# A change to a kernel

A Trainium2 kernel in Tile for eight cores. Each change is traced through the code before it is run; then its result is given, and at the end why.

## The inputs

From the reference program:

~~~python
kernel_name = 'mk_sandwich_d1_jaxref_r4_856e08'
~~~

The reference program's inputs, by name, type and shape, before any split over the cores:

~~~text
L0_attn_hidden_states: bfloat16 [4, 1024, 512]
L0_attn_W_in: bfloat16 [512, 2048]
L0_attn_b_in: bfloat16 [2048]
L0_attn_conv_w: bfloat16 [4, 1024]
L0_attn_conv_b: bfloat16 [1024]
L0_attn_W_x: bfloat16 [1024, 160]
L0_attn_W_dt: bfloat16 [128, 1024]
L0_attn_b_dt: bfloat16 [1024]
L0_attn_W_out: bfloat16 [1024, 512]
L0_attn_b_out: bfloat16 [512]
L0_attn_a_log: bfloat16 [1024, 16]
L0_attn_d_param: bfloat16 [1024]
L0_ffn_SU_ug: bfloat16 [512]
L0_ffn_SU_dp: bfloat16 [2048]
L0_ffn_Wscale_ug: bfloat16 [4096]
L0_ffn_Wscale_dp: bfloat16 [512]
L0_ffn_W_up: bfloat16 [2048, 512]
L0_ffn_W_gate: bfloat16 [2048, 512]
L0_ffn_W_down: bfloat16 [512, 2048]
~~~

## The kernel

This version passes the check below.

~~~python
import numpy as np
import ml_dtypes
from concourse import mybir
import concourse.bass as bass
AF = mybir.ActivationFunctionType
ALU = mybir.AluOpType
BF = mybir.dt.bfloat16
F32 = mybir.dt.float32
G = [list(range(8))]
W8 = ("core_a", "core_b", "hbm")
EPS = 1e-5
def input_shard_spec():
    return {
        "L0_attn_conv_w": (None, W8),
        "L0_attn_conv_b": (W8,),
        "L0_attn_W_x": (W8, None),
        "L0_attn_W_dt": (None, W8),
        "L0_attn_b_dt": (W8,),
        "L0_attn_a_log": (W8, None),
        "L0_attn_d_param": (W8,),
        "L0_ffn_W_up": (W8, None),
        "L0_ffn_W_gate": (W8, None),
        "L0_ffn_W_down": (W8, None),
        "L0_ffn_Wscale_dp": (W8,),
    }
def _had(n):
    h = np.array([[1.0]], dtype=np.float32)
    while h.shape[0] < n:
        h = np.block([[h, h], [h, -h]])
    return h
def kernel(tc, ins, outs):
    nc = tc.nc
    out = outs[0]
    I = {k.split("_", 2)[2]: v for k, v in ins.items()}
    x = I["hidden_states"]
    consts = np.zeros((128, 320), dtype=np.float32)
    consts[:, 0:128] = np.eye(128)
    consts[:, 128:256] = _had(128)
    consts[np.arange(128), 256 + np.arange(128) % 64] = 1.0
    table = nc.inline_tensor(consts.astype(ml_dtypes.bfloat16), name="consts")
    H4 = _had(4)
    pid = nc.sync.partition_id()
    from contextlib import ExitStack
    with ExitStack() as es:
        cp = es.enter_context(tc.sbuf_pool(name="cp", bufs=1))
        wp = es.enter_context(tc.sbuf_pool(name="wp", bufs=2))
        psm = es.enter_context(tc.psum_pool(name="psm", bufs=2))
        psd = es.enter_context(tc.psum_pool(name="psd", bufs=2))
        psy = es.enter_context(tc.psum_pool(name="psy", bufs=1))
        dp = es.enter_context(tc.tile_pool(name="dp", bufs=2, space=bass.MemoryType.DRAM))
        def misc(name, dt=F32, n=512):
            return psm.tile([128, n], dt, name=name, tag="misc")
        cst = cp.tile([128, 320], BF, name="cst")
        nc.scalar.dma_start(out=cst[:], in_=table[:])
        ident, had, mask = cst[:, 0:128], cst[:, 128:256], cst[:, 256:320]
        xo = cp.tile([128, 4, 512], BF, name="xo")
        for b0, b1 in ((0, 1), (1, 4)):
            for h in range(2):
                nc.sync.dma_start(
                    out=xo[64 * h:64 * h + 64, b0:b1, :],
                    in_=x[b0:b1, bass.ds(pid * 64 + 512 * h, 64), :].rearrange("b q f -> q b f"),
                )
            if b0 == 0:
                wi = cp.tile([128, 4, 256], BF, name="wi")
                bi = cp.tile([128, 2], BF, name="bi")
                for g in range(2):
                    nc.sync.dma_start(
                        out=wi[:, :, 128 * g:128 * g + 128],
                        in_=I["W_in"][:, bass.ds(pid * 128 + 1024 * g, 128)].rearrange("(c p) d -> p c d", p=128),
                    )
                for g in range(2):
                    nc.sync.dma_start(out=bi[:, g:g + 1], in_=I["b_in"][bass.ds(pid * 128 + 1024 * g, 128)].rearrange("(p o) -> p o", o=1))
        vec = cp.tile([128, 7], BF, name="vec")
        nc.scalar.dma_start(out=vec[:, 0:4], in_=I["conv_w"][:, :].rearrange("k d -> d k"))
        for j, k in enumerate(("conv_b", "b_dt", "d_param")):
            nc.scalar.dma_start(out=vec[:, 4 + j:5 + j], in_=I[k][:].rearrange("(p o) -> p o", o=1))
        wx = cp.tile([128, 160], BF, name="wx")
        nc.scalar.dma_start(out=wx[:], in_=I["W_x"][:, :])
        wdt = cp.tile([128, 128], BF, name="wdt")
        nc.sync.dma_start(out=wdt[:], in_=I["W_dt"][:, :])
        alog = cp.tile([128, 16], BF, name="alog")
        nc.sync.dma_start(out=alog[:], in_=I["a_log"][:, :])
        wo = cp.tile([128, 8, 512], BF, name="wo")
        bo = cp.tile([1, 512], BF, name="bo")
        wuwd = wp.tile([128, 4096], BF, name="wuwd", tag="og", bufs=1)
        wu = wuwd[:, 0:2048].rearrange("p (i f) -> p i f", i=4)
        wdn = wuwd[0:64, 2048:4096]
        fv = cp.tile([128, 38], BF, name="fv")
        wsd = cp.tile([64, 1], BF, name="wsd")
        def late_loads_1():
            for g, k in enumerate(("W_up", "W_gate")):
                nc.sync.dma_start(out=wu[:, 2 * g:2 * g + 2, :], in_=I[k][:, :].rearrange("(i p) f -> p i f", p=128))
            nc.sync.dma_start(out=fv[:, 36:38], in_=I["Wscale_ug"][bass.ds(pid * 256 + 2048, 256)].rearrange("(c p) -> p c", p=128))
            nc.sync.dma_start(out=wdn, in_=I["W_down"][:, :])
            nc.sync.dma_start(out=wsd[:], in_=I["Wscale_dp"][:].rearrange("(p o) -> p o", o=1))
        def late_loads_2():
            nc.sync.dma_start(out=fv[:, 0:4], in_=I["SU_ug"][:].rearrange("(c p) -> p c", p=128))
            nc.sync.dma_start(out=fv[:, 4:20], in_=I["SU_dp"][:].rearrange("(c p) -> p c", p=128))
            nc.sync.dma_start(out=fv[:, 20:36], in_=I["Wscale_ug"][0:2048].rearrange("(c p) -> p c", p=128))
            nc.sync.dma_start(out=bo[:], in_=I["b_out"][:].rearrange("(o f) -> o f", o=1))
            for j in range(4):
                nc.sync.dma_start(out=wo[:, 2 * j:2 * j + 2, :], in_=I["W_out"][256 * j:256 * j + 256, :].rearrange("(c p) f -> p c f", p=128))
        nhalf = cp.tile([128, 4], F32, name="nhalf")
        nc.vector.memset(nhalf[:], -0.5)
        ones = cp.tile([1, 128], BF, name="ones")
        nc.vector.memset(ones[:], 1.0)
        hid = [cp.tile([128, 1027], BF, name=f"hid{i}") for i in range(2)]
        for hh in hid:
            nc.vector.memset(hh[:, 0:3], 0.0)
        pay = cp.tile([128, 256], BF, name="pay")
        nc.vector.memset(pay[:, 128:256], 0.0)
        vecf = cp.tile([128, 7], F32, name="vecf")
        diag = cp.tile([128, 5, 128], BF, name="diag")
        A = cp.tile([128, 16], F32, name="A")
        mean1 = cp.tile([128, 4], F32, name="mean1")
        nmean1 = cp.tile([128, 4], F32, name="nmean1")
        rstd1 = cp.tile([128, 4], F32, name="rstd1")
        S = {}
        W = {}
        def small(name, n=1):
            return wp.tile([128, n], F32, name=name, tag=name)
        def ln1_stats(b0, b1):
            v1 = small("v1", 4)
            for b in range(b0, b1):
                st = small("st", 6)
                mv = small("mv", 2)
                nc.vector.bn_stats(st[:], xo[:, b, :])
                nc.vector.bn_aggr(mv[:], st[:])
                nc.vector.tensor_copy(mean1[:, b:b + 1], mv[:, 0:1])
                nc.vector.tensor_scalar(v1[:, b:b + 1], mv[:, 1:2], EPS, None, ALU.add)
            nc.gpsimd.tensor_tensor(rstd1[:, b0:b1], v1[:, b0:b1], nhalf[:, b0:b1], ALU.pow)
            nc.vector.tensor_scalar(nmean1[:, b0:b1], mean1[:, b0:b1], -1.0, None, ALU.mult)
        def collective(key, outs_, sems=1):
            c = tc.collective(replica_groups=G, shared_outs=[t[:] for t in outs_], sems=sems, stream=key)
            S[key] = (c, c.__enter__())
            return S[key][1]
        def close(key):
            S.pop(key)[0].__exit__(None, None, None)
        def a_norm(b):
            xn = wp.tile([128, 512], BF, name="xn", tag="xn", bufs=1)
            nc.vector.tensor_scalar(xn[:], xo[:, b, :], mean1[:, b:b + 1], rstd1[:, b:b + 1], ALU.subtract, ALU.mult)
            pt = psm.tile([128, 4, 128], BF, name="pt", tag="misc")
            for c in range(4):
                nc.tensor.transpose(pt[:, c, :], xn[:, 128 * c:128 * c + 128], ident)
            xt = wp.tile([128, 4, 128], BF, name="xt", tag="xt", bufs=1)
            nc.scalar.copy(xt[:], pt[:])
            S["xt", b] = xt
        def c1_ready(b):
            S["xg", b] = wp.tile([128, 8, 4, 128], BF, name="xg", tag="xg", bufs=1)
            collective("c1", [S["xg", b]])
        def c1_go(b):
            cc, xg = S["c1"][1], S["xg", b]
            inc = cc.remote_dma_broadcast_einops(
                xg[:].rearrange("p r c q -> p r (c q)"), S.pop(("xt", b))[:].rearrange("p c q -> p (c q)"),
                remote_sem=cc.sems[0], repeat="R p f -> S p R f")
            cc.wait_inc(cc.sems[0], inc, acquire=[xg[:]])
            close("c1")
        def a_hid(b):
            hd, xg = hid[b % 2], S["xg", b]
            for h in range(2):
                if h:
                    yield 1
                ph = misc("ph")
                for c in range(4):
                    nc.tensor.matmul(ph[:].rearrange("p (r q) -> p r q", r=8), wi[:, c, 0:128],
                                     xg[:, :, c, 64 * h:64 * h + 64], start=c == 0, stop=c == 3)
                nc.scalar.activation(hd[:, 3 + 512 * h:515 + 512 * h], ph[:], AF.Identity, bias=bi[:, 0:1])
        def a_conv(b):
            hd = hid[b % 2]
            cv = S["cv", b] = wp.tile([128, 8, 2, 64], BF, name="cv", tag="cv")
            for h in range(2):
                pc = misc("pc")
                for k in range(4):
                    nc.tensor.matmul(pc[:], diag[:, k, :], hd[:, k + 512 * h:k + 512 * h + 512], start=k == 0, stop=k == 3)
                if h == 0:
                    yield 1
                nc.scalar.activation(cv[:, :, h, :], pc[:].rearrange("p (s q) -> p s q", s=8), AF.Silu, bias=vec[:, 4:5])
        def a_gate(b):
            xg = S.pop(("xg", b))
            sg = S["sg", b] = wp.tile([128, 1024], BF, name="sg", tag="sg")
            for h in range(2):
                pg = misc("pg")
                for c in range(4):
                    nc.tensor.matmul(pg[:].rearrange("p (r q) -> p r q", r=8), wi[:, c, 128:256],
                                     xg[:, :, c, 64 * h:64 * h + 64], start=c == 0, stop=c == 3)
                nc.scalar.activation(sg[:, 512 * h:512 * h + 512], pg[:], AF.Silu, bias=bi[:, 1:2])
        def a_xp(b):
            xp = S["xp", b] = wp.tile([128, 8, 160], BF, name="xp", tag="xp", bufs=1)
            cvr = S["cv", b][:].rearrange("p s h q -> p s (h q)")
            for s0, s1 in ((0, 3), (3, 6), (6, 8)):
                pp = misc("pp")
                for s in range(s0, s1):
                    nc.tensor.matmul(pp[:, 160 * (s - s0):160 * (s - s0) + 160], cvr[:, s, :], wx[:], start=True, stop=True)
                nc.scalar.copy(xp[:, s0:s1, :].rearrange("p s f -> p (s f)"), pp[:, 0:160 * (s1 - s0)])
        def c2_ready(b):
            S["xr", b] = wp.tile([128, 8, 160], BF, name="xr", tag="xr", bufs=1)
            collective("c2", [S["xr", b]])
        def c2_go(b):
            cc, xr = S["c2"][1], S["xr", b]
            inc = cc.remote_dma_broadcast_einops(xr[:], S.pop(("xp", b))[:], remote_sem=cc.sems[0], rearrange="R p S f -> S p R f")
            cc.wait_inc(cc.sems[0], inc, acquire=[xr[:]])
            close("c2")
        def a_red(b):
            xr = S.pop(("xr", b))
            pr = misc("pr")
            for r in range(8):
                nc.tensor.matmul(pr[:, 0:128], xr[:, r, 0:128], ident, start=r == 0, stop=r == 7)
            for r in range(8):
                nc.tensor.matmul(pr[0:16, 128:256], xr[:, r, 144:160], ident, start=r == 0, stop=r == 7)
            for r in range(8):
                nc.tensor.matmul(pr[:, 256:272], ident, xr[:, r, 128:144], start=r == 0, stop=r == 7)
            yield 1
            nc.scalar.copy(pay[:, 0:128], pr[:, 0:128])
            nc.scalar.copy(pay[0:16, 128:256], pr[0:16, 128:256])
            bd = S["bd", b] = wp.tile([128, 16, 64], BF, name="bd", tag="xp", bufs=1)
            nc.vector.tensor_tensor(bd[:], pr[:, 256:272, None].to_broadcast([128, 16, 64]),
                                    mask[:, None, :].to_broadcast([128, 16, 64]), ALU.mult)
        def c3_ready(b):
            S["pyg", b] = wp.tile([128, 8, 256], BF, name="pyg", tag="pyg", bufs=1)
            S["bdg", b] = [wp.tile([128, 8, 4, 64], BF, name="bdg", tag="bdg", bufs=6) for _ in range(4)]
            collective("c3", [S["pyg", b]] + S["bdg", b], sems=2)
        def c3_go(b):
            cc, pyg, bdg, bd = S["c3"][1], S["pyg", b], S["bdg", b], S.pop(("bd", b))
            i0 = cc.remote_dma_broadcast_einops(pyg[:], pay[:], remote_sem=cc.sems[0], repeat="R p f -> S p R f")
            i1 = [cc.remote_dma_broadcast_einops(
                bdg[j][:].rearrange("p r n t -> p r (n t)"), bd[:, 4 * j:4 * j + 4, :].rearrange("p n t -> p (n t)"),
                remote_sem=cc.sems[1], repeat="R p f -> S p R f") for j in range(4)]
            cc.wait_inc(cc.sems[0], i0, acquire=[pyg[:]])
            cc.wait_inc(cc.sems[1], sum(i1), acquire=[t[:] for t in bdg])
            close("c3")
        def a_cd(b):
            pyg = S["pyg", b]
            cd = S["cd", b] = dp.tile([16, 1024], BF, name="cd", tag="cd")
            for h in range(2):
                nc.sync.dma_start(
                    out=cd[:, 512 * h:512 * h + 512].rearrange("n (r q) -> n r q", r=8),
                    in_=pyg[0:16, :, 128 + 64 * h:192 + 64 * h])
        def a_cb(b, j):
            t = S["cb", b, j] = wp.tile([128, 2, 1024], BF, name="cb", tag="cb", bufs=4)
            nc.sync.dma_start(
                out=t[:].rearrange("p n t -> p (n t)"),
                in_=S["cd", b][2 * j:2 * j + 2, :].rearrange("n t -> (n t)").rearrange("(o f) -> o f", o=1).to_broadcast([128, 2048]))
        def a_delta(b):
            pyg = S["pyg", b]
            dl = S["dl", b] = wp.tile([128, 1024], F32, name="dl", tag="dl")
            for h in range(2):
                pd = misc("pd")
                nc.tensor.matmul(pd[:].rearrange("p (r q) -> p r q", r=8), wdt[:], pyg[:, :, 64 * h:64 * h + 64], start=True, stop=True)
                nc.scalar.activation(dl[:, 512 * h:512 * h + 512], pd[:], AF.Softplus, bias=vec[:, 5:6])
        def a_dx(b):
            dx = S["dx", b] = wp.tile([128, 8, 2, 64], BF, name="dx", tag="dx", bufs=1)
            nc.vector.tensor_tensor(dx[:].rearrange("p r h q -> p h r q"), S["dl", b][:].rearrange("p (h r q) -> p h r q", h=2, r=8),
                                    S["cv", b][:].rearrange("p r h q -> p h r q"), ALU.mult)
        def a_dxt(b):
            px = psm.tile([128, 8, 128], BF, name="px", tag="misc")
            dxr = S.pop(("dx", b))[:].rearrange("p r h q -> p r (h q)")
            for r in range(8):
                nc.tensor.transpose(px[:, r, :], dxr[:, r, :], ident)
            dxt = S["dxt", b] = wp.tile([128, 8, 128], BF, name="dxt", tag="dxt")
            nc.scalar.copy(dxt[:], px[:])
        def p_up_scale():
            wsg = cp.tile([128, 2], F32, name="wsg")
            nc.vector.tensor_scalar(wsg[:], fv[:, 36:38], float(512 ** -0.5), None, ALU.mult)
            for i in range(2):
                nc.vector.tensor_scalar(wu[:, 2 + i, :], wu[:, 2 + i, :], wsg[:, i:i + 1], None, ALU.mult)
        def p_up_t():
            wos = S["wos"] = wp.tile([128, 4, 2, 256], BF, name="wos", tag="act", bufs=2)
            for i in range(4):
                pw = psm.tile([128, 4, 128], BF, name="pw", tag="misc")
                for c in range(4):
                    nc.tensor.transpose(pw[:, c, :], wu[:, i, 128 * c:128 * c + 128], ident)
                nc.scalar.copy(wos[:, :, i // 2, 128 * (i % 2):128 * (i % 2) + 128], pw[:])
        def c6_ready():
            W["wug"] = cp.tile([128, 8, 4, 2, 256], BF, name="wug")
            collective("c6", [W["wug"]])
        def c6_go():
            cc, wug = S["c6"][1], W["wug"]
            inc = cc.remote_dma_broadcast_einops(
                wug[:].rearrange("p r c g i -> p r (c g i)"), S.pop("wos")[:].rearrange("p c g i -> p (c g i)"),
                remote_sem=cc.sems[0], repeat="R p f -> S p R f")
            cc.wait_inc(cc.sems[0], inc, acquire=[wug[:]])
            close("c6")
        def p_dn_scale():
            wsf = cp.tile([64, 1], F32, name="wsf")
            nc.vector.tensor_copy(wsf[:], wsd[:])
            nc.vector.tensor_scalar(wdn, wdn, wsf[:, 0:1], None, ALU.mult)
        def p_dn_t():
            pw = psm.tile([128, 16, 64], BF, name="pw2", tag="misc")
            for c in range(16):
                nc.tensor.transpose(pw[:, c, :], wdn[:, 128 * c:128 * c + 128], ident[0:64, 0:64])
            b0 = S["b0"] = wp.tile([128, 1024], F32, name="b0", tag="act", bufs=2)
            nc.scalar.copy(b0[:], pw[:].rearrange("p c o -> p (c o)"))
        def p_dn_fly(eng):
            b0 = S.pop("b0")
            b1 = wp.tile([128, 1024], F32, name="b1", tag="da", bufs=3)
            bb = S["bb"] = wp.tile([128, 1024], BF, name="bb", tag="fo", bufs=1)
            src, dst = b0, b1
            for s in range(4):
                hh = 64 << s
                d = bb if s == 3 else dst
                sv = src[:].rearrange("p (a two f) -> p a two f", two=2, f=hh)
                dv = d[:].rearrange("p (a two f) -> p a two f", two=2, f=hh)
                eng.tensor_tensor(dv[:, :, 0, :], sv[:, :, 0, :], sv[:, :, 1, :], ALU.add)
                eng.tensor_tensor(dv[:, :, 1, :], sv[:, :, 0, :], sv[:, :, 1, :], ALU.subtract)
                src, dst = d, src
        def p_dn_h():
            rsc = cp.tile([128, 16], F32, name="rsc")
            nc.vector.tensor_tensor(rsc[:], fv[:, 4:20], fv[:, 20:36], ALU.mult)
            nc.vector.tensor_scalar(rsc[:], rsc[:], float(2.0 ** -10), None, ALU.mult)
            wdo = S["wdo"] = wp.tile([128, 16, 64], BF, name="wdo", tag="x1", bufs=1)
            bb = S.pop("bb")
            for h in range(2):
                ph = misc("phd")
                nc.tensor.matmul(ph[:], had, bb[:, 512 * h:512 * h + 512], start=True, stop=True)
                nc.vector.tensor_tensor(wdo[:, 8 * h:8 * h + 8, :], ph[:].rearrange("p (c o) -> p c o", c=8),
                                        rsc[:, 8 * h:8 * h + 8, None].to_broadcast([128, 8, 64]), ALU.mult)
        def c7_ready():
            W["wdg"] = cp.tile([128, 8, 16, 64], BF, name="wdg")
            collective("c7", [W["wdg"]])
        def c7_go():
            cc, wdg = S["c7"][1], W["wdg"]
            inc = cc.remote_dma_broadcast_einops(
                wdg[:].rearrange("p r c o -> p r (c o)"), S.pop("wdo")[:].rearrange("p c o -> p (c o)"),
                remote_sem=cc.sems[0], repeat="R p f -> S p R f")
            cc.wait_inc(cc.sems[0], inc, acquire=[wdg[:]])
            close("c7")
        def p_hsu():
            suf = cp.tile([128, 8], F32, name="suf")
            nc.vector.tensor_copy(suf[:, 0:4], fv[:, 0:4])
            nc.vector.tensor_scalar(suf[:, 4:8], fv[:, 0:4], -1.0, None, ALU.mult)
            hsu = W["hsu"] = cp.tile([128, 8, 128], BF, name="hsu")
            for j in range(8):
                nc.vector.tensor_scalar(hsu[:, j, :], had, suf[:, j:j + 1], None, ALU.mult)
        def p_wo():
            ws = cp.tile([128, 8], F32, name="ws")
            nc.vector.tensor_reduce(ws[:], wo[:], mybir.AxisListType.X, ALU.add)
            nc.vector.tensor_scalar(ws[:], ws[:], 1.0 / 512, None, ALU.mult)
            for r in range(8):
                nc.vector.tensor_scalar(wo[:, r, :], wo[:, r, :], ws[:, r:r + 1], None, ALU.subtract)
            bs = cp.tile([1, 1], F32, name="bs")
            nc.vector.tensor_reduce(bs[:], bo[:], mybir.AxisListType.X, ALU.add)
            nc.vector.tensor_scalar(bs[:], bs[:], 1.0 / 512, None, ALU.mult)
            nc.vector.tensor_scalar(bo[:], bo[:], bs[:, 0:1], None, ALU.subtract)
        def rstd_of(ss, tag):
            ve = small(tag + "e")
            rs = small(tag + "r")
            nc.vector.tensor_scalar(ve[:], ss[:], 1.0 / 512, EPS, ALU.mult, ALU.add)
            yield 1
            nc.gpsimd.tensor_tensor(rs[:], ve[:], nhalf[:, 0:1], ALU.pow)
            return rs
        def c4_ready(b):
            S["yr", b] = wp.tile([128, 8, 128], BF, name="yr", tag="yr", bufs=1)
            collective("c4", [S["yr", b]])
        def c4_go(b):
            cc, yr = S["c4"][1], S["yr", b]
            inc = cc.remote_dma_broadcast_einops(yr[:], S.pop(("yg", b))[:], remote_sem=cc.sems[0], rearrange="R p S f -> S p R f")
            cc.wait_inc(cc.sems[0], inc, acquire=[yr[:]])
            close("c4")
        def f_mid(b):
            yr = S.pop(("yr", b))
            po = misc("po")
            nc.tensor.matmul(po[:], ones[:], bo[:], start=True, stop=False)
            for r in range(8):
                nc.tensor.matmul(po[:], yr[:, r, :], wo[:, r, :], start=False, stop=r == 7)
            jk = wp.tile([128, 512], BF, name="jk", tag="sf")
            ss = small("ss2")
            nc.scalar.activation(jk[:], po[:], AF.Square, accum_out=ss[:])
            rs2 = yield from rstd_of(ss, "l2")
            x1 = S["x1", b] = wp.tile([128, 512], F32, name="x1", tag="x1", bufs=1)
            nc.vector.scalar_tensor_tensor(x1[:], po[:], rs2[:, 0:1], xo[:, b, :], ALU.mult, ALU.add)
            yield 1
            jk = wp.tile([128, 512], BF, name="jk", tag="sf")
            ss = small("ss3")
            nc.scalar.activation(jk[:], x1[:], AF.Square, bias=nmean1[:, b:b + 1], accum_out=ss[:])
            rs3 = yield from rstd_of(ss, "l3")
            xm = wp.tile([128, 512], BF, name="xm", tag="xn", bufs=1)
            nc.vector.tensor_scalar(xm[:], x1[:], mean1[:, b:b + 1], rs3[:, 0:1], ALU.subtract, ALU.mult)
            yield 1
            pt = psm.tile([128, 4, 128], BF, name="pt2", tag="misc")
            for c in range(4):
                nc.tensor.transpose(pt[:, c, :], xm[:, 128 * c:128 * c + 128], ident)
            xt = wp.tile([128, 4, 128], BF, name="xt2", tag="xt", bufs=1)
            nc.scalar.copy(xt[:], pt[:])
            yield 1
            ph = misc("phx")
            for k in range(4):
                for c in range(4):
                    nc.tensor.matmul(ph[:, 128 * k:128 * k + 128], W["hsu"][:, c + (0 if H4[k, c] > 0 else 4), :],
                                     xt[:, c, :], start=c == 0, stop=c == 3)
            hx = S["hx", b] = wp.tile([128, 4, 128], BF, name="hx", tag="hx", bufs=1)
            nc.scalar.copy(hx[:], ph[:].rearrange("p (k q) -> p k q", k=4))
            S["act", b] = wp.tile([128, 16, 128], BF, name="act", tag="act", bufs=2)
        def f_gu(b, g0):
            hx, act = S["hx", b], S["act", b]
            sfs = []
            def proj(g, grp):
                pq = misc("pq")
                for j in range(4):
                    ch = 4 * grp + j
                    for c in range(4):
                        nc.tensor.matmul(pq[:, 128 * j:128 * j + 128],
                                         W["wug"][:, ch // 2, c, g, 128 * (ch % 2):128 * (ch % 2) + 128],
                                         hx[:, c, :], start=c == 0, stop=c == 3)
                return pq
            for grp in (g0, g0 + 1):
                pq = proj(1, grp)
                sf = wp.tile([128, 512], BF, name="sf", tag="sf")
                nc.scalar.activation(sf[:], pq[:], AF.Silu)
                sfs.append(sf)
            yield 1
            for grp, sf in zip((g0, g0 + 1), sfs):
                pq = proj(0, grp)
                nc.vector.tensor_tensor(act[:, 4 * grp:4 * grp + 4, :].rearrange("p c q -> p (c q)"), pq[:], sf[:], ALU.mult)
        def f_down(b):
            act = S.pop(("act", b))
            pf = misc("pf")
            for c in range(16):
                nc.tensor.matmul(pf[:].rearrange("p (r o) -> p r o", r=8), act[:, c, :], W["wdg"][:, :, c, :], start=c == 0, stop=c == 15)
                if c == 7:
                    yield 1
            st = small("st", 6)
            mv = small("mv", 2)
            nc.vector.bn_stats(st[:], pf[:])
            nc.vector.bn_aggr(mv[:], st[:])
            ve = small("l4e")
            rs = small("l4r")
            nc.vector.tensor_scalar(ve[:], mv[:, 1:2], EPS, None, ALU.add)
            yield 1
            nc.gpsimd.tensor_tensor(rs[:], ve[:], nhalf[:, 0:1], ALU.pow)
            fo = wp.tile([128, 512], F32, name="fo", tag="fo", bufs=1)
            nc.vector.tensor_scalar(fo[:], pf[:], mv[:, 0:1], rs[:, 0:1], ALU.subtract, ALU.mult)
            ob = S["ob", b] = wp.tile([128, 512], BF, name="ob", tag="ob", bufs=1)
            nc.vector.tensor_tensor(ob[:], fo[:], S.pop(("x1", b))[:], ALU.add)
        def c5_ready(b):
            S["og", b] = wp.tile([128, 8, 512], BF, name="og", tag="og", bufs=1)
            collective("c5", [S["og", b]])
        def c5_go(b):
            cc, og = S["c5"][1], S["og", b]
            inc = cc.remote_dma_broadcast_einops(og[:], S.pop(("ob", b))[:], remote_sem=cc.sems[0], repeat="R p f -> S p R f")
            cc.wait_inc(cc.sems[0], inc, acquire=[og[:]])
            close("c5")
        def f_store(b):
            og = S.pop(("og", b))
            for h in range(2):
                nc.sync.dma_start(
                    out=out[b, 512 * h:512 * h + 512, :].rearrange("(r q) f -> q r f", r=8),
                    in_=og[64 * h:64 * h + 64, :, :])
        def s_exp(g):
            b, n = divmod(g, 16)
            da = S["da", g] = wp.tile([128, 1024], F32, name="da", tag="da", bufs=3)
            nc.scalar.activation(da[:], S["dl", b][:], AF.Exp, scale=A[:, n:n + 1])
        def s_dbx(g):
            b, n = divmod(g, 16)
            pb = S["pb", g] = psd.tile([128, 1024], F32, name="pb", tag="pb")
            dxt, bdg = S["dxt", b], S["bdg", b]
            for r in range(8):
                for h in range(2):
                    nc.tensor.matmul(pb[:, 512 * h + 64 * r:512 * h + 64 * r + 64],
                                     dxt[64 * h:64 * h + 64, r, :], bdg[n // 4][64 * h:64 * h + 64, r, n % 4, :], start=True, stop=True)
        def s_scan(g):
            hs = S["hs", g] = wp.tile([128, 1024], BF, name="hs", tag="hs", bufs=3)
            nc.vector.tensor_tensor_scan(hs[:], S.pop(("da", g))[:], S.pop(("pb", g))[:], 0.0, ALU.mult, ALU.add)
        def s_hc(g, eng):
            b, n = divmod(g, 16)
            hc = S["hc", g] = wp.tile([128, 1024], BF, name="hc", tag="hc", bufs=2)
            eng.tensor_tensor(hc[:], S.pop(("hs", g))[:], S["cb", b, n // 2][:, n % 2, :], ALU.mult)
        def s_sum(g):
            b, n = divmod(g, 16)
            if n == 0:
                ya = S["ya"] = psy.tile([128, 1024], F32, name="ya", tag="ya")
                for h in range(2):
                    nc.tensor.matmul(ya[:, 512 * h:512 * h + 512].rearrange("p (s q) -> p s q", s=8), diag[:, 4, :],
                                     S["cv", b][:, :, h, :], start=True, stop=False)
            hc = S.pop(("hc", g))
            for h in range(2):
                nc.tensor.matmul(S["ya"][:, 512 * h:512 * h + 512], ident, hc[:, 512 * h:512 * h + 512], start=False, stop=n == 15)
        def s_yg(b):
            yg = S["yg", b] = wp.tile([128, 8, 128], BF, name="yg", tag="yg", bufs=1)
            nc.vector.tensor_tensor(yg[:].rearrange("p s (h q) -> p h s q", h=2),
                                    S.pop("ya")[:].rearrange("p (h s q) -> p h s q", h=2, s=8),
                                    S["sg", b][:].rearrange("p (h s q) -> p h s q", h=2, s=8), ALU.mult)
        ET = mybir.EngineType
        with tc.manual_schedule(engines={ET.PE, ET.Activation, ET.DVE, ET.Pool, ET.SP}):
            late_loads_1()
            ln1_stats(0, 1)
            a_norm(0)
            c1_ready(0)
            nc.scalar.activation(A[:], alog[:], AF.Exp)
            c1_go(0)
            nc.vector.tensor_copy(vecf[:], vec[:])
            for j in range(5):
                nc.vector.tensor_scalar(diag[:, j, :], ident, vecf[:, (0, 1, 2, 3, 6)[j]:(1, 2, 3, 4, 7)[j]], None, ALU.mult)
            nc.vector.tensor_scalar(A[:], A[:], -1.0, None, ALU.mult)
            ln1_stats(1, 4)
            p_up_scale()
            p_dn_scale()
            list(a_hid(0))
            c2_ready(0)
            list(a_conv(0))
            a_xp(0)
            c2_go(0)
            late_loads_2()
            a_gate(0)
            p_dn_t()
            p_dn_fly(nc.vector)
            c3_ready(0)
            list(a_red(0))
            c3_go(0)
            a_norm(1)
            p_up_t()
            a_cd(0)
            a_delta(0)
            a_dx(0)
            a_dxt(0)
            for j in range(4):
                a_cb(0, j)
            s_exp(0)
            s_exp(1)
            s_dbx(0)
            c1_ready(1)
            c1_go(1)
            p_dn_h()
            p_hsu()
            side = {}
            def at(g, f, *a):
                side.setdefault(g, []).append((f, a))
            def run(g):
                todo = sorted(side.pop(g, []), key=lambda e: getattr(e[0], '__name__', '')[-3:] != "_go")
                while todo:
                    f, a = todo.pop(0)
                    it = f if a is None else f(*a)
                    if it is not None:
                        k = next(it, 0)
                        if k:
                            side.setdefault(g + k, []).append((it, None))
            def now(f, *a):
                it = f(*a)
                if it is not None:
                    for _ in it:
                        pass
            at(0, p_wo)
            at(0, c6_ready)
            at(1, c6_go)
            at(5, c7_ready)
            at(6, c7_go)
            for b in range(4):
                o = 16 * b
                for j in range(4, 8):
                    at(o + 2 * j - 7, a_cb, b, j)
                if b < 3:
                    at(o + 0, a_hid, b + 1)
                    at(o + 2, a_conv, b + 1)
                    at(o + 3, a_gate, b + 1)
                    at(o + 4, a_xp, b + 1)
                    at(o + 4, c2_ready, b + 1)
                    at(o + 5, c2_go, b + 1)
                    at(o + 7, a_red, b + 1)
                    at(o + 8, c3_ready, b + 1)
                    at(o + 9, c3_go, b + 1)
                    at(o + 11, a_cd, b + 1)
                    at(o + 11, a_delta, b + 1)
                    at(o + 12, a_dx, b + 1)
                    at(o + 13, a_dxt, b + 1)
                    for j in range(4):
                        at(o + (12, 13, 14, 15)[j], a_cb, b + 1, j)
                    if b < 2:
                        at(o + 11, a_norm, b + 2)
                        at(o + 12, c1_ready, b + 2)
                        at(o + 13, c1_go, b + 2)
                if b < 3:
                    f = o + 16
                    at(f + 1, s_yg, b)
                    at(f + 1, c4_ready, b)
                    at(f + 2, c4_go, b)
                    at(f + 5, f_mid, b)
                    at(f + 12, f_gu, b, 0)
                    at(f + 14, f_gu, b, 2)
                    at(f + 16, f_down, b)
                    at(f + 18, c5_ready, b)
                    at(f + 19, c5_go, b)
                    at(f + 22, f_store, b)
            for g in range(64):
                if g + 2 < 64:
                    s_exp(g + 2)
                if g + 1 < 64:
                    s_dbx(g + 1)
                s_scan(g)
                if g > 1:
                    s_sum(g - 2)
                run(g)
                s_hc(g, nc.vector if g == 63 else nc.gpsimd)
            s_sum(62)
            s_sum(63)
            while side:
                run(min(side))
            c4_ready(3)
            s_yg(3)
            c4_go(3)
            now(f_mid, 3)
            now(f_gu, 3, 0)
            now(f_gu, 3, 2)
            c5_ready(3)
            now(f_down, 3)
            c5_go(3)
            f_store(3)
~~~

## The check

Each version is built for the chip and then run in the instruction-level simulator with its race detector on. The run must end, and the outputs must be finite and agree with the reference within bounds. A version can fail by a data race, a semaphore race, a deadlock, NaN or inf, wrong values, a read of memory that it has not written, or a refusal by the build. The simulator fills memory that was never written with NaN and refuses most reads of bytes that still belong to an earlier tile. Tile gives a tile its slot at its first write; tiles of one tag take their slots in the order in which the code first writes them, while other ready work may be reordered; a deadlock over slots is found when the kernel is built.

## Change 1, to the kernel above

~~~diff
--- before.py
+++ after.py
@@ -168,12 +168,14 @@
         def a_conv(b):
             hd = hid[b % 2]
             cv = S["cv", b] = wp.tile([128, 8, 2, 64], BF, name="cv", tag="cv")
+            pcs = []
             for h in range(2):
                 pc = misc("pc")
                 for k in range(4):
                     nc.tensor.matmul(pc[:], diag[:, k, :], hd[:, k + 512 * h:k + 512 * h + 512], start=k == 0, stop=k == 3)
-                if h == 0:
-                    yield 1
+                pcs.append(pc)
+            yield 1
+            for h, pc in enumerate(pcs):
                 nc.scalar.activation(cv[:, :, h, :], pc[:].rearrange("p (s q) -> p s q", s=8), AF.Silu, bias=vec[:, 4:5])
         def a_gate(b):
             xg = S.pop(("xg", b))
@@ -307,7 +309,7 @@
             rsc = cp.tile([128, 16], F32, name="rsc")
             nc.vector.tensor_tensor(rsc[:], fv[:, 4:20], fv[:, 20:36], ALU.mult)
             nc.vector.tensor_scalar(rsc[:], rsc[:], float(2.0 ** -10), None, ALU.mult)
-            wdo = S["wdo"] = wp.tile([128, 16, 64], BF, name="wdo", tag="x1", bufs=1)
+            wdo = S["wdo"] = wp.tile([128, 16, 64], BF, name="wdo", tag="x1", bufs=2)
             bb = S.pop("bb")
             for h in range(2):
                 ph = misc("phd")
@@ -362,12 +364,14 @@
             nc.tensor.matmul(po[:], ones[:], bo[:], start=True, stop=False)
             for r in range(8):
                 nc.tensor.matmul(po[:], yr[:, r, :], wo[:, r, :], start=False, stop=r == 7)
+            yield 1
             jk = wp.tile([128, 512], BF, name="jk", tag="sf")
             ss = small("ss2")
             nc.scalar.activation(jk[:], po[:], AF.Square, accum_out=ss[:])
+            x1 = S["x1", b] = wp.tile([128, 512], F32, name="x1", tag="x1", bufs=2)
+            nc.scalar.copy(x1[:], po[:])
             rs2 = yield from rstd_of(ss, "l2")
-            x1 = S["x1", b] = wp.tile([128, 512], F32, name="x1", tag="x1", bufs=1)
-            nc.vector.scalar_tensor_tensor(x1[:], po[:], rs2[:, 0:1], xo[:, b, :], ALU.mult, ALU.add)
+            nc.vector.scalar_tensor_tensor(x1[:], x1[:], rs2[:, 0:1], xo[:, b, :], ALU.mult, ALU.add)
             yield 1
             jk = wp.tile([128, 512], BF, name="jk", tag="sf")
             ss = small("ss3")
@@ -402,8 +406,9 @@
                                          W["wug"][:, ch // 2, c, g, 128 * (ch % 2):128 * (ch % 2) + 128],
                                          hx[:, c, :], start=c == 0, stop=c == 3)
                 return pq
-            for grp in (g0, g0 + 1):
-                pq = proj(1, grp)
+            pqs = [proj(1, grp) for grp in (g0, g0 + 1)]
+            yield 1
+            for pq in pqs:
                 sf = wp.tile([128, 512], BF, name="sf", tag="sf")
                 nc.scalar.activation(sf[:], pq[:], AF.Silu)
                 sfs.append(sf)
@@ -418,17 +423,19 @@
                 nc.tensor.matmul(pf[:].rearrange("p (r o) -> p r o", r=8), act[:, c, :], W["wdg"][:, :, c, :], start=c == 0, stop=c == 15)
                 if c == 7:
                     yield 1
+            fo = wp.tile([128, 512], F32, name="fo", tag="fo", bufs=1)
+            nc.scalar.copy(fo[:], pf[:])
+            yield 1
             st = small("st", 6)
             mv = small("mv", 2)
-            nc.vector.bn_stats(st[:], pf[:])
+            nc.vector.bn_stats(st[:], fo[:])
             nc.vector.bn_aggr(mv[:], st[:])
             ve = small("l4e")
             rs = small("l4r")
             nc.vector.tensor_scalar(ve[:], mv[:, 1:2], EPS, None, ALU.add)
             yield 1
             nc.gpsimd.tensor_tensor(rs[:], ve[:], nhalf[:, 0:1], ALU.pow)
-            fo = wp.tile([128, 512], F32, name="fo", tag="fo", bufs=1)
-            nc.vector.tensor_scalar(fo[:], pf[:], mv[:, 0:1], rs[:, 0:1], ALU.subtract, ALU.mult)
+            nc.vector.tensor_scalar(fo[:], fo[:], mv[:, 0:1], rs[:, 0:1], ALU.subtract, ALU.mult)
             ob = S["ob", b] = wp.tile([128, 512], BF, name="ob", tag="ob", bufs=1)
             nc.vector.tensor_tensor(ob[:], fo[:], S.pop(("x1", b))[:], ALU.add)
         def c5_ready(b):
@@ -525,7 +532,7 @@
             def at(g, f, *a):
                 side.setdefault(g, []).append((f, a))
             def run(g):
-                todo = sorted(side.pop(g, []), key=lambda e: getattr(e[0], '__name__', '')[-3:] != "_go")
+                todo = sorted(side.pop(g, []), key=lambda e: 1 if e[1] is None else 0 if e[0].__name__.endswith("_go") else 2)
                 while todo:
                     f, a = todo.pop(0)
                     it = f if a is None else f(*a)
@@ -545,6 +552,7 @@
             at(6, c7_go)
             for b in range(4):
                 o = 16 * b
+                f = o + 16
                 for j in range(4, 8):
                     at(o + 2 * j - 7, a_cb, b, j)
                 if b < 3:
@@ -564,21 +572,19 @@
                     for j in range(4):
                         at(o + (12, 13, 14, 15)[j], a_cb, b + 1, j)
                     if b < 2:
-                        at(o + 11, a_norm, b + 2)
-                        at(o + 12, c1_ready, b + 2)
-                        at(o + 13, c1_go, b + 2)
-                if b < 3:
-                    f = o + 16
+                        at(o + 6, a_norm, b + 2)
+                        at(o + 6, c1_ready, b + 2)
+                        at(o + 7, c1_go, b + 2)
+                    at(f + 0, c4_ready, b)
                     at(f + 1, s_yg, b)
-                    at(f + 1, c4_ready, b)
                     at(f + 2, c4_go, b)
                     at(f + 5, f_mid, b)
                     at(f + 12, f_gu, b, 0)
-                    at(f + 14, f_gu, b, 2)
-                    at(f + 16, f_down, b)
-                    at(f + 18, c5_ready, b)
-                    at(f + 19, c5_go, b)
-                    at(f + 22, f_store, b)
+                    at(f + 15, f_gu, b, 2)
+                    at(f + 20, f_down, b)
+                    at(f + 23, c5_ready, b)
+                    at(f + 24, c5_go, b)
+                    at(f + 28, f_store, b)
             for g in range(64):
                 if g + 2 < 64:
                     s_exp(g + 2)
~~~

### Trace

1. The hunks in diff order.
 - `a_conv`: both `pc` tiles (PSUM tag `misc`, 2 slots) are written before the `yield`; both Silu reads come after it.
 - `p_dn_h`: `wdo`, tag `x1`, goes to `bufs=2`.
 - `f_mid`: adds a `yield` after the `po` matmuls; ScalarE copies `po` into `x1` (`bufs=2`); `scalar_tensor_tensor` works in place on `x1`.
 - `f_gu`: both gate `pq` tiles are written, then a new `yield`, then both Silus.
 - `f_down`: ScalarE copies `pf` into `fo`, a new `yield`, and statistics and normalisation from `fo`.
 - `run`: sort order is `_go` 0, resumed generators 1, new calls 2.
 - Schedule: `a_norm`/`c1` move to o+6, o+6, o+7; `c4_ready` to f+0; `f_gu` 2 to f+15, `f_down` to f+20, `c5` to f+23/f+24, `f_store` to f+28.

2. Slot rule for `misc`. Does a third tile take any free slot, or strictly the older one? In the passing code `a_conv` left `pc` of h=0 open at o+2. At o+3 `a_gate` was registered before the resumed generator and sorted equal, so two `pg` tiles ran first. Under strict alternation `pg` of h=1 would need the open `pc` slot, whose Silu follows `pg`'s Silu on ScalarE, which is a cycle. That code builds, so slots come from a free pool. One held tile leaves one slot to cycle; two held tiles with any other `misc` write whose ScalarE read precedes their own would hang.

3. Trace of `misc` over one period, k = g−o with o = 16m, m = 1 or 2, where batch m−1 is in its f stages and batch m−2 in its tail.
 - k=0: `f_gu` 2 of the earlier batch resumes (key 1) and frees both `pq`; then `a_hid` writes and drains `ph`.
 - k=1: the up projections (two `pq`, drained by VectorE in turn), then `a_hid` h=1.
 - k=2: `a_conv` holds two. The rest is `c4_go`, with no `misc`.
 - k=3: `a_conv` resumes with key 1, ahead of `a_gate` with key 2. Under the old sort `a_gate` would have run first with both slots held; the new key closes that hang.
 - k=4: `f_down` was registered in an earlier loop trip than `a_xp`, so it starts first and holds `pf`. The three `pp` tiles cycle through the other slot, each drained by its copy.
 - k=5: `f_down` resumes, finishes `pf`, copies it out; `f_mid` then writes `po`.
 - k=6: `f_mid` resumes and drains `po`; then `a_norm` uses `pt`.
 - k=7 to 8: `pr` is held alone.
 - k=10: `pt2`. k=11: `phx`, then two `pd`, each drained.
 - k=12: `f_gu` 0 holds two; `a_dx`, `a_cb` and `f_store` use no `misc`.
 - k=13: `f_gu` resumes before `a_dxt` writes `px`.
 - k=14: up projections. k=15: `f_gu` 2 holds two; only `a_cb` is beside it.
 The main-loop calls use `psd` and `psy`. No point has two held and a third wanted.

4. First and last trips. `list(a_conv(0))` drains its two tiles with nothing between. After g=63, `while side` runs 64 (Silus), 65 (up), 68 to 71 (`f_down(2)`), 71 `c5_ready`, 72 `c5_go`, 76 `f_store`. Batch 3 then runs straight through `now`, which never interleaves. No hold crosses another tile there.

5. Do generators finish before their consumers? `f_mid` starts at f+5 and stops at 6, 7, 8, 9, 10, 11; `hx` and `act` exist at f+11, before `f_gu` at f+12. `f_gu` 0 ends at f+14, `f_gu` 2 at f+17, `f_down` begins at f+20 and ends at f+23, creating `ob`. `c5_go` at f+24 pops it. All names exist.

6. Tag `x1`. `x1(b)` lives from f+6 to f+23; `x1(b+1)` is first written at f+22. With one slot the ScalarE copy would wait at f+22 on a VectorE add one step later; two slots hold both. `x1(b+2)` comes at f+38. `wdo` is gone after g=6. Both calls say `bufs=2`.

7. Space. The addition is 2048 B per partition, on a nearly full memory. `cp` with 32 B rounding: large tiles 73,984 (among them `wug` 32,768, `wdg` 16,384, `wo` 8192, `hid` 4160, `xo` 4096) plus 672 of small ones, 74,656. `wp`: `og` 8192, `xn` and `xt` 2048, `xg` 8192, `cv` 4096, `sg` 4096, `xp` and `xr` 5120, `pyg` 4096, `bdg` 24,576, `cb` 16,384, `dl` 8192, `dx` 2048, `dxt` 4096, `act` 8192, `da` 12,288, `fo` 2048, `x1` 4096, `yr` and `yg` 4096, `sf` 2048, `hx` and `ob` 2048, `hs` 6144, `hc` 4096, small tags 704: 136,896. The total is 211,552 B. The Trainium skill, on the SBUF page, gives 224 KiB less a 16 KiB descriptor scratch, about 208 KiB. About 1,200 B remain; it fits, narrowly.

8. Operands. `nc.scalar.copy(x1[:], po[:])` and `nc.scalar.copy(fo[:], pf[:])` read fp32 PSUM and write fp32 SBUF, which the PSUM page of the Trainium skill allows ScalarE. The in-place VectorE operations use identical input and output ranges. Values are the same fp32 numbers as before.

9. `fo`, `sf`, `act`. `fo` (one slot) lives f+21 to f+23; the next is at f+37. `sf` has two slots: Silus at f+13, used at f+14; at f+16, used at f+17; `jk` at f+22. `act(b)` ends at f+21. No cycle.

10. Moved `c1`. Is `xg` (one slot) still read when `c1_ready(b+2)` opens at o+6? Its last reader is `a_gate(b+1)` at o+3, before it. `xt` is written at o+6, sent at o+7; `xt2` follows at o+10 and waits for that send. `xn` at o+6, `xm` at o+9. `mean1` and `rstd1` for all batches were made by `ln1_stats(1, 4)`.

11. Open collectives: c4 k=0 to 2, c2 4 to 5, c1 6 to 7, c5 7 to 8, c3 8 to 9, c7 at g=5 to 6. At shared steps `_go` sorts first, so one closes before the next opens. `yr` was last read by the earlier `f_mid` at k=5 of its period; `c4_ready(3)` before `s_yg(3)` is the same order in the tail. `yg` exists at f+1, before `c4_go`. `og` is stored at f+28, reopened at f+39.

12. `a_red` now resumes before `c3_ready`; `bd` exists when `c3_go` pops it at o+9, and tag `xp` was freed by the `c2` send. `s_yg` at f+1 still precedes `s_sum` of n=0 at f+2 for the single `ya`.

13. Weighing: the riskiest access is the double hold of `misc` in `a_conv` and `f_gu`, closed by the line `1 if e[1] is None`. Second is space, with roughly 1.2 KiB spare. No fault was met; the forecast is a pass.

Verdict before the run: it passes the check (chance of passing: 88 in 100).

### Result

The version passed the check.

## Why change 1 passed

A near version deadlocked:

~~~text
concourse.bass_interp.DeadlockException: Deadlock detected!
Tile cb_1722 (needed by I-1723, InstDMACopy from kernel.py::242) is waiting for a slot of tag 'cb' (without tag= or offset=, a tile's tag is its name) of pool 'wp' (bufs=4); all of that tag's slots are held by cb_1289, cb_1351, cb_1603, cb_1654.
Tile pt_1607 (needed by I-1608, InstMatmult from kernel.py::144) is waiting for a slot of tag 'misc' of pool 'psm' (bufs=2); all of that tag's slots are held by pq_1567, pq_1584.
[cut]
~~~

From that version to this one:

~~~diff
--- before.py
+++ after.py
@@ -310,5 +310,5 @@
             nc.vector.tensor_tensor(rsc[:], fv[:, 4:20], fv[:, 20:36], ALU.mult)
             nc.vector.tensor_scalar(rsc[:], rsc[:], float(2.0 ** -10), None, ALU.mult)
-            wdo = S["wdo"] = wp.tile([128, 16, 64], BF, name="wdo", tag="x1", bufs=1)
+            wdo = S["wdo"] = wp.tile([128, 16, 64], BF, name="wdo", tag="x1", bufs=2)
             bb = S.pop("bb")
             for h in range(2):
@@ -369,5 +369,5 @@
             ss = small("ss2")
             nc.scalar.activation(jk[:], po[:], AF.Square, accum_out=ss[:])
-            x1 = S["x1", b] = wp.tile([128, 512], F32, name="x1", tag="x1", bufs=1)
+            x1 = S["x1", b] = wp.tile([128, 512], F32, name="x1", tag="x1", bufs=2)
             nc.scalar.copy(x1[:], po[:])
             rs2 = yield from rstd_of(ss, "l2")
@@ -564,5 +564,5 @@
                     at(o + 5, c2_go, b + 1)
                     at(o + 7, a_red, b + 1)
-                    at(o + 7, c3_ready, b + 1)
+                    at(o + 8, c3_ready, b + 1)
                     at(o + 9, c3_go, b + 1)
                     at(o + 11, a_cd, b + 1)
@@ -573,7 +573,7 @@
                         at(o + (12, 13, 14, 15)[j], a_cb, b + 1, j)
                     if b < 2:
-                        at(o + 12, a_norm, b + 2)
-                        at(o + 13, c1_ready, b + 2)
-                        at(o + 14, c1_go, b + 2)
+                        at(o + 6, a_norm, b + 2)
+                        at(o + 6, c1_ready, b + 2)
+                        at(o + 7, c1_go, b + 2)
                     at(f + 0, c4_ready, b)
                     at(f + 1, s_yg, b)
@@ -582,8 +582,8 @@
                     at(f + 12, f_gu, b, 0)
                     at(f + 15, f_gu, b, 2)
-                    at(f + 18, f_down, b)
-                    at(f + 21, c5_ready, b)
-                    at(f + 22, c5_go, b)
-                    at(f + 25, f_store, b)
+                    at(f + 20, f_down, b)
+                    at(f + 23, c5_ready, b)
+                    at(f + 24, c5_go, b)
+                    at(f + 28, f_store, b)
             for g in range(64):
                 if g + 2 < 64:
~~~

The place that could most easily break is tag `misc`: two slots, and `f_gu` now yields holding both as `pq`. A third `misc` tile issued before the resume waits for Silus that stand later on ScalarE.

`at(o + 6, a_norm, b + 2)` keeps it right. At k=6 the resumed `f_mid` has key 1 and drains `po` before `a_norm` writes `pt`. At k=12, beside `at(f + 12, f_gu, b, 0)`, no `misc` writer remains.

The near version had `at(o + 12, a_norm, b + 2)`. From the code, g=28 is the first meeting: `f_gu(0, 0)` and `a_norm(3)` both have key 2, and `f_gu` was registered a trip earlier. The message matches: `pt_1607` waits, with `pq_1567` and `pq_1584` holding the slots. The copy of `pt` precedes the Silus on ScalarE, so neither frees. The `cb_1722` wait is likely downstream.

That version's `at(f + 18, f_down, b)` would also hold `pf` at g=34 while `a_conv` takes two slots (not run in isolation); f+20 avoids that. The rule, that a waiting tile needs a released slot, comes from the message; the order comes from `run`. The deadlock was found while building, so nothing reached a chip.

The trace in hindsight. The forecast was right. Step 3 decided it: its walk over k puts `a_norm` at k=6 after `po` is drained, and finds at k=12 that "`a_dx`, `a_cb` and `f_store` use no `misc`", exactly the meeting that killed the near version. One detail is false and harmless: step 10 credits `ln1_stats(1, 4)` with `mean1` and `rstd1` for all batches, but batch 0's come from `ln1_stats(0, 1)`; the moved `a_norm` calls serve only batches 2 and 3. The space sum recounts to 74,656 + 136,896 = 211,552 B, leaving about 1,200 B. Step 11 leaves out c6, open from g=0 to 1, which overlaps no other collective. Step 13 credits the sort key with closing the double hold; the key protects resumed generators, while the timetable protects the fresh `a_norm`, as step 3 had shown. Step 2's free-pool reading was an inference about the builder; the build is consistent with it. The pass settles the space and slot doubts for the builder.

To carry over. When a generator is changed to yield while holding every slot of a PSUM tag, list each other writer of that tag scheduled between the yield and the resume, including fresh calls at the same step that were registered later.
